# A change to a kernel

A Trainium2 kernel in raw Bass. Each change is traced through the code before it is run; then its result is given, and at the end why.

## The inputs

The reference program's inputs, by name, type and shape:

~~~text
x: float32 [8, 256, 128]
ctx_1024: float32 [8, 256, 128]
L0_attn_w_qkv: float32 [384, 128]
L0_attn_b_qkv: float32 [384]
L0_attn_w_out: float32 [128, 128]
L0_attn_b_out: float32 [128]
L0_xattn_gamma_x: float32 [128]
L0_xattn_beta_x: float32 [128]
L0_xattn_gamma_l: float32 [128]
L0_xattn_beta_l: float32 [128]
L0_xattn_Wq: float32 [128, 512]
L0_xattn_Wkv: float32 [128, 1024]
L0_xattn_Wo: float32 [512, 128]
L0_ffn_router_w: float32 [8, 128]
L0_ffn_W1: float32 [8, 128, 512]
L0_ffn_b1: float32 [8, 512]
L0_ffn_W2: float32 [8, 512, 128]
L0_ffn_b2: float32 [8, 128]
~~~

## The kernel

This version passes the check below. Parts that the changes do not touch are left out, as marked.

~~~python
import math
from contextlib import ExitStack
import numpy as np
import concourse.bass as bass
from concourse import mybir
ALU = mybir.AluOpType
ACT = mybir.ActivationFunctionType
AX = mybir.AxisListType.X
F32 = mybir.dt.float32
F16 = mybir.dt.float16
BF16 = mybir.dt.bfloat16
I32 = mybir.dt.int32
P = 128
NB, S, D = 8, 256, 128
NT = NB * S // P
NH, DH = 16, 8
XH, XD = 8, 64
INNER = XH * XD
KC = 2 * S // P
NE, FF = 8, 512
FC = FF // P
# ... lines 22 to 29 left out
def shape_constants():
    c = np.zeros((P, C_END), np.float32)
    c[:, C_ID:C_ID + P] = np.eye(P)
    half = XD // 2
# ... lines 34 to 45 left out
class Step:
    def __init__(self, t=None, r=None):
        self.t = t
        if r is None:
            self.f, self.a, self.b, self.c = t + 1, t, t - 1, t - 2
            self.F, self.A, self.B, self.C = (0 <= n < NB for n in (t + 1, t, t - 1, t - 2))
        else:
            self.f, self.a, self.b, self.c = r + 3, r + 2, r + 1, r
            self.F = self.A = self.B = self.C = True
            self.t = None
# ... lines 56 to 67 stand in the diff
        u += ["oT", "att"] * self.A + ["pT3", "o2T0", "o2T1", "xo"] * self.B
        return u
    def use(self, name):
        here = self.uses()
        at = here.index(name)
        bank = at % 2
        local = at // 2
        def rises(t):
            n = len(Step(t).uses())
            return (n + 1 - bank) // 2
        if self.t is not None:
            return bank, sum(rises(t) for t in range(-1, self.t)) + local
        before = sum(rises(t) for t in range(-1, 2))
        return bank, self.r * rises(2) + (before + local)
def each_step(engine, body):
    for t in (-1, 0, 1):
        body(Step(t))
    with engine.Fori(0, 5) as r:
        body(Step(r=r))
    for t in (7, 8, 9):
        body(Step(t))
def wait(engine, sem, value):
    if not isinstance(value, int) or value > 0:
        engine.wait_ge(sem, value)
def build(nc, x, ctx_in, wqkv, bqkv, wout, bout, gam, wq, wk, wks, wv, wo, wr, w1, b1, w2, b2, cst, sel, out):
    ctx = ExitStack()
    with ctx:
        def sb(name, shape, dt=F32):
            return ctx.enter_context(nc.sbuf_tensor(name, shape, dt))
        def pb(name, shape, dt=F32):
            return ctx.enter_context(nc.psum_tensor(name, shape, dt))
        def sem(name):
            return ctx.enter_context(nc.semaphore(name))
        xs = sb("xs", [P, NT, D])
        cx = sb("cx", [P, NT, D])
        vall = sb("vall", [P, NT, D])
        y3 = vall
        yT = cx[:, :, :].rearrange("p t d -> p (t d)")
# ... lines 106 to 110 left out
        gam_s = sb("gam_s", [P, 4])
        wq_s = sb("wq_s", [P, INNER])
        wk_s = sb("wk_s", [P, INNER])
        wks_s = sb("wks_s", [P, INNER])
        wv_s = sb("wv_s", [P, INNER])
# ... lines 116 to 132 left out
        mv2 = sb("mv2", [P, 4, 2])
        var4 = sb("var4", [P, 4])
        lv4 = sb("lv4", [P, 4])
        rs4 = sb("rs4", [P, 4])
        xn = sb("xn", [P, 2, D])
        xnT = sb("xnT", [P, S])
        qk = sb("qk", [P, 2, 2 * D])
        ss = sb("ss", [P, 2, 2, NH])
        l2 = sb("l2", [P, 2, 2, NH])
        qn = sb("qn", [P, 2, 2, D])
        sq = qn[:, :, :, :].rearrange("p k c d -> p k (c d)")
# ... lines 144 to 146 left out
        X = sb("X", [P, NH, 2, S])
        L = sb("L", [P, NH, 2, S])
        ncol = sb("ncol", [P, NH, 2])
        rcol = sb("rcol", [P, NH, 2])
        vp = sb("vp", [P, NH, 2, DH + 2])
        aoT = sb("aoT", [P, 4, S])
        den = sb("den", [P, 2, NH])
        rden = sb("rden", [P, 2, NH])
        o = sb("o", [P, 2, D])
        oT = sb("oT", [P, S])
        cn = sb("cn", [P, 2, D])
        cT = sb("cT", [P, S])
# ... lines 159 to 172 stand in the diff
        mT = sb("mT", [XH, S], BF16)
        E = sb("E", [P, 2, KC, S])
        sel_f = E[:, :, :, :].rearrange("p a b c -> p (a b c)")[0:XH, 0:XH * P]
        rpv = sb("rpv", [P, 2, 4])
        oh = sb("oh", [XD + 1, 4, S])
        o2 = sb("o2", [P, 2, INNER])
        o2T = sb("o2T", [P, 4, S])
        yn = sb("yn", [P, 2, D])
        yTs = sb("yTs", [P, S])
        Xf = X[:, :, :, :].rearrange("p a b c -> p (a b c)")
        w1_s = Xf[:, 0:NE * FF].rearrange("p (e f) -> p e f", e=NE)
        w2_s = Xf[:, NE * FF:2 * NE * FF].rearrange("p (e c d) -> p e c d", e=NE, c=FC)
# ... lines 185 to 188 left out
        G = Lf[:, 2 * NT * P:4 * NT * P].bitcast(BF16).rearrange("p (r q) -> p r q", r=4)
        o2f = o2[:, :, :].rearrange("p a b -> p (a b)")
        probs, tmp8, hot = (o2f[:, n * NT * NE:(n + 1) * NT * NE].rearrange("p (t e) -> p t e", t=NT) for n in range(3))
        hotb = o2f[:, 768:768 + NT * NE // 2].bitcast(BF16).rearrange("p (t e) -> p t e", t=NT)
        dest = o2f[:, 832:832 + NT].bitcast(I32)
        r16 = o2f[:, 848:848 + 6 * NT].rearrange("p (n t) -> p n t", n=6)
        eqd = o2f[:, 512:512 + 2 * P].rearrange("p (r q) -> p r q", r=2)
        zero = aoT[:, :, :].rearrange("p g q -> p (g q)")[:, 0:CAP]
# ... lines 197 to 204 stand in the diff
        psW = pb("psW", [P, 2, 512])
        psC = pb("psC", [P, 2, 512])
        psS = pb("psS", [P, KC, S])
        psA = pb("psA", [P, 512])
        psP = pb("psP", [P, 512])
        psAg = psA[:, :].rearrange("p (g q) -> p g q", g=2)
        psPh = psP[:, :].rearrange("p (h q) -> p h q", h=2)
        ring = [psC[:, 0, :], psC[:, 1, :], psS[:, 0:2, :].rearrange("p a b -> p (a b)"),
                psS[:, 2:4, :].rearrange("p a b -> p (a b)")]
        psR = psA[:, 0:NT * NE].rearrange("p (t e) -> p t e", t=NT)
        x_loaded, ctx_loaded, attn_w_loaded = sem("x_loaded"), sem("ctx_loaded"), sem("attn_w_loaded")
        xattn_w_loaded, exp_b_loaded, exp_w_loaded = sem("xattn_w_loaded"), sem("exp_b_loaded"), sem("exp_w_loaded")
        dve_consts = sem("dve_consts")
        x_var_ready, x_rs_ready = sem("x_var_ready"), sem("x_rs_ready")
        work_filled = [sem(f"work_filled{n}") for n in range(2)]
        work_read = [sem(f"work_read{n}") for n in range(2)]
        xn_ready, ss_ready, l2_ready, stack_ready = sem("xn_ready"), sem("ss_ready"), sem("l2_ready"), sem("stack_ready")
        cos_done, clip_done, ln_done, diff_done = sem("cos_done"), sem("clip_done"), sem("ln_done"), sem("diff_done")
        act_chain, kern_done, vp_ready, av_done = sem("act_chain"), sem("kern_done"), sem("vp_ready"), sem("av_done")
        ao_stored, o_ready, oh_stored = sem("ao_stored"), sem("o_ready"), sem("oh_stored")
# ... lines 225 to 231 stand in the diff
        zeroed, scattered = sem("zeroed"), sem("scattered")
        xin_loaded = [sem(f"xin_loaded{n}") for n in range(4)]
        xinT_filled, xinT_ready = sem("xinT_filled"), sem("xinT_ready")
        h_filled, h_stored, y_filled, y_stored = sem("h_filled"), sem("h_stored"), sem("y_filled"), sem("y_stored")
        gathered, final_ready, out_done = sem("gathered"), sem("final_ready"), sem("out_done")
        y_saved = [sem(f"y_saved{n}") for n in range(2)]
        block = ctx.enter_context(nc.Block())
        def W(s, name):
            bank, n = s.use(name)
            return bank, n, psW[:, bank, :]
        blocks = [(0, blk) for blk in range(4)] + [(e, 0) for e in range(1, NE)]
        def store_hidden(eng, m, first):
# ... lines 244 to 247 left out
            for c in range(first, FC, 2):
                eng.wait_ge(h_filled, FC * m + c + 1)
                dst, src, bias = hT[m % 2][:, c, 0:width], ring[c][:, 0:width], b1_s[:, e, c:c + 1]
                if first == 0:
                    eng.activation(dst, src, ACT.Relu, bias=bias).then_inc(h_even, 1)
                else:
                    eng.tensor_scalar(dst, src, bias, 0.0, ALU.add, ALU.max).then_inc(h_odd, 1)
        h_even, h_odd = sem("h_even"), sem("h_odd")
        ybank = [psP[:, :], psW[:, 1, :]]
        @block.sync
        def _(sp):
            sp.dma_start(xs[:, :, :], x.rearrange("(t p) d -> p t d", p=P)).then_inc(x_loaded, 16)
            for dst, src in ((cst_s, cst), (wqkv_s, wqkv), (bqkv_s, bqkv), (wout_s, wout), (bout_s, bout)):
                sp.dma_start(dst[:, :], src).then_inc(attn_w_loaded, 16)
            sp.dma_start(cx[:, :, :], ctx_in.rearrange("(t p) d -> p t d", p=P)).then_inc(ctx_loaded, 16)
            for dst, src in ((gam_s, gam), (wk_s, wk), (wks_s, wks), (wv_s, wv), (wq_s, wq), (sel_f, sel), (wr_s, wr)):
                sp.dma_start(dst if dst is sel_f else dst[:, :], src).then_inc(xattn_w_loaded, 16)
            sp.dma_start(wo_s[:, :, :], wo.rearrange("(c p) d -> p c d", p=P)).then_inc(xattn_w_loaded, 16)
            sp.dma_start(b1_s[:, :, :], b1.rearrange("p (e c) -> p e c", e=NE)).then_inc(exp_b_loaded, 16)
            sp.dma_start(b2_s[:, :], b2).then_inc(exp_b_loaded, 16)
            sp.wait_ge(dve_consts, 1)
# ... lines 269 to 290 stand in the diff
                if e > 4:
                    sp.wait_ge(xinT_filled, e - 4)
                row = (e - 1) * CAP
                sp.dma_start(xin[:, r, 0:2, :], x_slots[row:row + 2 * P, :].rearrange("(c p) d -> p c d", p=P))\
                  .then_inc(xin_loaded[r], 16)
                sp.dma_start(xin[0:CAP - 2 * P, r, 2, :], x_slots[row + 2 * P:row + CAP, :]).then_inc(xin_loaded[r], 16)
            for e in range(1, NE):
                r = e % 2
                sp.wait_ge(y_stored, 4 + e)
# ... lines 300 to 302 left out
                sp.dma_start(y_slots[row + 2 * P:row + CAP, :], yo[0:CAP - 2 * P, r, 2, :]).then_inc(y_saved[r], 16)
            out_v = out.rearrange("(t p) d -> p t d", p=P)
            for n in range(4):
                sp.wait_ge(final_ready, n + 1)
                sp.dma_start(out_v[:, 4 * n:4 * n + 4, :], xs[:, 4 * n:4 * n + 4, :]).then_inc(out_done, 16)
            sp.wait_ge(out_done, 64)
            for r in range(2):
                sp.wait_ge(y_saved[r], 32 * len(range(r or 2, NE, 2)))
            sp.wait_ge(zeroed, 16 * 7)
# ... lines 312 to 323 stand in the diff
            for t in range(NT):
                pool.indirect_dma_start(x_slots, bass.IndirectOffsetOnAxis(ap=dest[:, t:t + 1], axis=0),
                                        y3[:, t, :], None, bounds_check=SLOTS - 1, oob_is_err=False)\
                    .then_inc(scattered, 16)
            for r in range(2):
                pool.wait_ge(y_saved[r], 32 * len(range(r or 2, NE, 2)))
            pool.wait_ge(y_stored, 4)
            for t in range(NT):
                pool.indirect_dma_start(res[:, t, :], None, y_slots,
                                        bass.IndirectOffsetOnAxis(ap=dest[:, t:t + 1], axis=0),
                                        bounds_check=SLOTS - 1, oob_is_err=False).then_inc(gathered, 16)
        @block.scalar
        def _(act):
# ... lines 337 to 341 left out
            def head(s, h):
                act.wait_ge(scores_done, s.b * XH + h + 1)
                wait(act, pv_done, s.b * XH + h - 1)
                act.activation(E[:, h % 2, :, :], psS[:, :, :], ACT.Exp).then_inc(exps_done, 1)
            def store_head(s, h):
                act.wait_ge(pv_done, s.b * XH + h + 1)
                if h >= 4:
                    bank, u, _ = W(s, f"pT{h // 2 - 2}")
                    act.wait_ge(work_filled[bank], u + 1)
                act.activation(oh[:, h % 4, :], psPh[0:XD + 1, h % 2, :], ACT.Copy).then_inc(oh_stored, 1)
            def inv_std(c, var, rs, value):
                act.wait_ge(var, value)
                act.activation(lv4[:, c:c + 2], var4[:, c:c + 2], ACT.Ln)
# ... lines 355 to 367 stand in the diff
                        act.wait_ge(clip_done, s.a * 8 + 2 * g + 2)
                        act.activation(L[:, hs, :, :], X[:, hs, :, :], ACT.Ln, bias=1.0)
                        act.activation(X[:, hs, :, :], X[:, hs, :, :], ACT.Ln, bias=1.0, scale=-1.0)\
# ... lines 371 to 387 stand in the diff
                        act.wait_ge(diff_done, s.a * 4 + g + 1)
                        xg = X[:, 4 * g:4 * g + 4, :, :]
                        act.activation(xg, xg, ACT.Tanh, scale=0.25).then_inc(act_chain, 1)
                    for g in range(4):
                        act.wait_ge(act_chain, s.a * 12 + g + 1)
                        xg = X[:, 4 * g:4 * g + 4, :, :]
# ... lines 394 to 399 left out
                def kernel_value(g):
                    act.wait_ge(act_chain, s.a * 12 + 8 + g + 1)
                    xg = X[:, 4 * g:4 * g + 4, :, :]
                    act.activation(xg, xg, ACT.Exp, scale=DECAY).then_inc(kern_done, 1)
# ... lines 404 to 427 left out
        def norm_pair(dve, dst, src, mean, rs, done):
            for c in range(2):
                last = dve.tensor_scalar(dst(c), src(c), mean(c), rs(c), ALU.subtract, ALU.mult)
            last.then_inc(done, 1)
        @block.vector
        def _(dve):
            dve.memset(zero[:, :], 0.0).then_inc(dve_consts, 1)
# ... lines 435 to 450 left out
            dve.tensor_scalar(lnvar[:, :], mv[:, :, 1], LN_EPS, None, ALU.add).then_inc(x_var_ready, 1)
# ... lines 452 to 455 left out
            dve.tensor_copy(sel_s[:, :], sel_f).then_inc(dve_consts, 1)
            dve.wait_ge(x_rs_ready, 1)
            def flat(ap):
                return ap.rearrange("p a b -> p (a b)")
            def body(s):
                def filled(name):
# ... lines 462 to 467 stand in the diff
                              lambda c: lnrs[:, bass.ds(2 * s.f + c, 1)], xn_ready)
                if s.B:
# ... lines 470 to 475 stand in the diff
                if s.B:
# ... lines 477 to 548 stand in the diff
                if s.F:
                    dve.wait_ge(l2_ready, s.f + 1)
                    for kind in range(2):
                        dve.tensor_tensor(
                            qn[:, kind, :, :].rearrange("p c (h d) -> p c h d", h=NH),
                            qk[:, :, kind * D:kind * D + D].rearrange("p c (h d) -> p c h d", h=NH),
                            l2[:, :, kind, :].rearrange("p c (h a) -> p c h a", a=1).to_broadcast([P, 2, NH, DH]), ALU.mult)
                    dve.drain()
                    def twice(ap):
                        return ap.rearrange("p g (a d) -> p g a d", a=1).to_broadcast([P, 2 * NH, 2, DH])
                    for kind in range(2):
                        unit = qn[:, kind, :, :].rearrange("p c (h d) -> p (c h) d", h=NH)
                        high = stack[:, kind, :, 0:3:2, :] if kind == 0 else stack[:, kind, :, 0:2, :]
                        dve.tensor_copy(high, twice(unit))
                    dve.drain()
                    for kind in range(2):
                        unit = qn[:, kind, :, :].rearrange("p c (h d) -> p (c h) d", h=NH)
                        low = stack[:, kind, :, 1:4:2, :] if kind == 0 else stack[:, kind, :, 2:4, :]
                        last = dve.tensor_tensor(low, twice(unit), twice(stack[:, kind, :, 0, :]), ALU.subtract)
                    last.then_inc(stack_ready, 1)
                if s.B:
                    for n in range(2 * XH):
                        read, w = filled(f"mx{n}")
                        dve.tensor_reduce(out=mx[:, n % 2, n // 2:n // 2 + 1], in_=w, op=ALU.max, axis=AX).then_inc(read, 1)
                    dve.drain()
                    dve.tensor_scalar(negm[:, :, :], mx[:, :, :], -1.0, None, ALU.mult).then_inc(negm_ready, 1)
                if s.F:
                    for name, dst in (("qS", qT), ("kS", kT)):
                        read, w = filled(name)
                        dve.tensor_copy(dst[:, :, :].rearrange("p a b -> p (a b)"), w.bitcast(F16)).then_inc(read, 1)
                if s.B:
                    read, w = filled("mT")
                    dve.tensor_copy(mT[:, :], w[0:XH, :].bitcast(BF16)[:, 0:S]).then_inc(read, 1)
                def norm_heads(n):
                    read, w = filled(f"pT{n}")
                    heads = w[:, 0:4 * (XD + 1)].rearrange("p (h q d) -> p h q d", h=2, q=2)
                    dve.reciprocal(rpv[:, n % 2, :].rearrange("p (h q) -> p h q", h=2), heads[:, :, :, XD])
                    dve.drain()
                    dst = o2[:, :, 2 * n * XD:(2 * n + 2) * XD].rearrange("p q (h d) -> p h q d", h=2)
                    dve.tensor_tensor(dst, heads[:, :, :, 0:XD],
                                      rpv[:, n % 2, :].rearrange("p (h q a) -> p h q a", h=2, a=1).to_broadcast([P, 2, 2, XD]),
                                      ALU.mult).then_inc(read, 1)
                def statistics(c, sources, scale, shift, ready):
                    dve.drain()
                    for n, src in enumerate(sources):
                        dve.bn_stats(st2[:, c + n, :], src)
                    dve.drain()
                    for n in range(2):
# ... lines 597 to 616 stand in the diff
                            dve.wait_ge(cos_done, s.f * 8 + 2 * g + pair + 1)
                            dve.tensor_scalar(X[:, 4 * g + 2 * pair:4 * g + 2 * pair + 2, :, :].rearrange("p a b c -> p (a b c)"),
# ... lines 619 to 629 stand in the diff
                    norm_heads(1)
                if s.A:
                    aos = []
                    for q in range(2):
                        read, w = filled(f"ao{q}")
                        aos.append((read, w.rearrange("p (h d) -> p h d", h=NH)))
                        dve.tensor_scalar(den[:, q, :], aos[q][1][:, :, DH + 1], 1e-12, None, ALU.mult)
                    dve.drain()
                    for q in range(2):
                        dve.tensor_tensor(den[:, q, :], den[:, q, :], aos[q][1][:, :, DH], ALU.max)
# ... lines 640 to 642 left out
                    for q in range(2):
                        dve.tensor_tensor(o[:, q, :].rearrange("p (h d) -> p h d", h=NH), aos[q][1][:, :, 0:DH],
                                          rden[:, q, :].rearrange("p (h a) -> p h a", a=1).to_broadcast([P, NH, DH]),
                                          ALU.mult).then_inc(aos[q][0], 1)
# ... lines 647 to 649 left out
                if s.A:
                    read, w = filled("oT")
                    dve.tensor_copy(oT[:, :], w[:, 0:S]).then_inc(read, 1)
                    read, w = filled("att")
                    xa = xs[:, bass.ds(2 * s.a, 2), :]
                    dve.tensor_tensor(xa, xa,
                                      w[:, 0:S].rearrange("p (c d) -> p c d", c=2), ALU.add).then_inc(read, 1)
                    statistics(0, [flat(xs[:, bass.ds(2 * s.a + c, 1), :]) for c in range(2)],
                               1.0 + LN_EPS, LN_EPS * LN_EPS, x1_var_ready)
                if s.B:
                    norm_heads(3)
                    for n in range(2):
                        read, w = filled(f"o2T{n}")
                        dve.tensor_copy(o2T[:, 2 * n:2 * n + 2, :].rearrange("p a b -> p (a b)"), w).then_inc(read, 1)
                    read, w = filled("xo")
                    xo_t = xs[:, bass.ds(2 * s.b, 2), :]
                    dve.tensor_tensor(xo_t, xo_t, w[:, 0:S].rearrange("p (c d) -> p c d", c=2), ALU.add).then_inc(read, 1)
# ... lines 667 to 734 left out
            def store_inputs(m):
                e = blocks[m][0]
                dve.wait_ge(xinT_filled, e)
                if e > 2:
                    dve.wait_ge(h_filled, FC * (m - 1))
# ... lines 740 to 761 left out
            for n in range(4):
                dve.wait_ge(gathered, 16 * NT) if n == 0 else None
                dve.tensor_tensor(xs[:, 4 * n:4 * n + 4, :], xs[:, 4 * n:4 * n + 4, :],
                                  res[:, 4 * n:4 * n + 4, :], ALU.add).then_inc(final_ready, 1)
        @block.tensor
        def _(pe):
            pe.wait_ge(attn_w_loaded, 80)
            pe.wait_ge(dve_consts, 2)
            def body(s):
                def fill(name):
                    bank, u, w = W(s, name)
                    wait(pe, work_read[bank], u)
                    return work_filled[bank], w
                def stored(name):
                    bank, u, _ = W(s, name)
                    pe.wait_ge(work_read[bank], u + 1)
                def turn(name, src, ready, value):
                    pe.wait_ge(ready, value)
                    full, w = fill(name)
# ... lines 781 to 790 stand in the diff
                        if c == 0:
                            stored("xnT")
# ... lines 793 to 798 stand in the diff
                            stored("ctxT")
# ... lines 800 to 826 stand in the diff
                        mm = pe.matmul(w[:, c * NE:(c + 1) * NE], yTs[:, c * P:(c + 1) * P], wr_s[:, :],
# ... lines 828 to 838 stand in the diff
                        full, w = fill(name)
                        wv_ = w.bitcast(F16).rearrange("p (g c t) -> p g c t", g=4, c=2)
                        for g in range(4):
                            for c in range(2):
                                src = stack[:, kind, c * NH + 4 * g:c * NH + 4 * g + 4, :, :].rearrange("p h s d -> p (h s d)")
                                mm = pe.transpose(wv_[:, g, c, :], src, id16[:, :])
                        mm.then_inc(full, 1)
                if s.B:
                    pe.wait_ge(negm_ready, s.b + 1)
                    full, w = fill("mT")
                    for c in range(2):
                        mm = pe.transpose(w[0:XH, :].bitcast(BF16)[:, c * P:(c + 1) * P], negm[:, c, :], idb[:, :])
                    mm.then_inc(full, 1)
                def scores(h):
# ... lines 853 to 863 stand in the diff
                    pe.wait_ge(exps_done, s.b * XH + h + 1)
                    wait(pe, oh_stored, s.b * XH + h)
                    for c in range(KC):
                        mm = pe.matmul(psPh[0:XD + 1, h % 2, :], V[:, c, h, :], E[:, h % 2, c, :],
                                       start=(c == 0), stop=(c == KC - 1))
                    mm.then_inc(pv_done, 1)
                def attention(g):
                    pe.wait_ge(vp_ready, s.a * 4 + g + 1)
                    wait(pe, ao_stored, s.a * 4 + g - 1)
                    for c in range(2):
                        for j in range(4):
                            h = 4 * g + j
                            mm = pe.matmul(psAg[32 * j:32 * j + DH + 2, g % 2, :], vp[:, h, c, :], X[:, h, c, :],
                                           start=(c == 0), stop=(c == 1), tile_position=(0, 32 * j))
                    mm.then_inc(av_done, 1)
                def cosines(g, pair):
                    if g == 0 and pair == 0:
                        stored("kS")
                    wait(pe, clip_done, s.f * 8 + 2 * g + pair)
                    for c in range(2):
                        for m in range(2):
                            j = 2 * pair + m
                            rows = slice(32 * j, 32 * j + 32)
                            mm = pe.matmul(psC[:, m, c * S:(c + 1) * S], kT[rows, g, c * P:(c + 1) * P], qT[rows, g, :],
# ... lines 888 to 894 stand in the diff
                    full, w = fill(f"pT{n}")
                    for m in range(2):
                        for q in range(2):
                            at = (2 * m + q) * (XD + 1)
                            mm = pe.transpose(w[:, at:at + XD + 1], oh[:, (2 * n + m) % 4, q * P:(q + 1) * P],
                                              ident[0:XD + 1, 0:XD + 1])
                    mm.then_inc(full, 1)
                for g in range(4):
                    if s.A:
# ... lines 904 to 916 left out
                if s.A:
                    pe.wait_ge(ao_stored, s.a * 4 + 4)
                    for q in range(2):
                        full, w = fill(f"ao{q}")
                        for g in range(4):
                            mm = pe.transpose(w[:, g * P:(g + 1) * P], aoT[:, g, q * P:(q + 1) * P], ident)
                        mm.then_inc(full, 1)
# ... lines 924 to 1075 left out
~~~

## The check

Each version is built for the chip and then run in the instruction-level simulator with its race detector on. The run must end, and the outputs must be finite and agree with the reference within bounds. A version can fail by a data race, a semaphore race, a deadlock, NaN or inf, wrong values, a read of memory that it has not written, or a refusal by the build. The simulator fills memory that was never written with NaN and refuses most reads of bytes that still belong to an earlier tile.

## Change 1, to the kernel above

~~~diff
--- before.py
+++ after.py
@@ -56,12 +56,9 @@
             self.r = r
     def uses(self):
         u = []
-        u += ["xnT"] * self.F + ["ctxT"] * self.B
-        u += [f"qkv{c}" for c in range(2)] * self.F
-        u += [f"kx{n}" for n in range(4)] * self.B + [f"v{n}" for n in range(2)] * self.B
-        u += ["yT"] * self.C + ["latT"] * self.B
-        u += ["v2", "v3", "q0", "q1", "kl0", "kl1"] * self.B
-        u += ["logits"] * self.C
+        u += ["latT"] * self.B + ["xnT"] * self.F + ["ctxT", "q0", "q1"] * self.B
+        u += ["qkv0", "qkv1"] * self.F + ["kl0", "kl1", "kx0", "kx1", "kx2", "kx3"] * self.B
+        u += ["yT", "logits"] * self.C
         u += [f"mx{n}" for n in range(2 * XH)] * self.B
         u += ["qS", "kS"] * self.F + ["mT"] * self.B
         u += ["pT0", "pT1"] * self.B + ["ao0", "ao1"] * self.A + ["pT2"] * self.B
@@ -159,14 +156,10 @@
         ln = sb("ln", [P, 2, D])
         lT = sb("lT", [P, S])
         kcs = sb("kcs", [P, 4, 2, S])
-        k1 = sb("k1", [P, 4, 2 * S], F16)
-        k2 = sb("k2", [P, 4, 2 * S], F16)
-        q1 = sb("q1", [P, 4, S], F16)
-        q2 = sb("q2", [P, 4, S], F16)
-        KS = sb("KS", [P, XH, 2 * S], F16)
-        QQ = sb("QQ", [P, 2, XH, S], F16)
-        Q1 = QQ[:, 0]
-        Q2 = QQ[:, 1]
+        kf = sb("kf", [P, 4, 2 * S])
+        qf = sb("qf", [P, 4, S])
+        kb = sb("kb", [P, 4, 2 * S], BF16)
+        qb = sb("qb", [P, 4, S], BF16)
         V = sb("V", [P, KC, XH, XD + 1])
         mx = sb("mx", [P, 2, XH])
         negm = sb("negm", [P, 2, XH], BF16)
@@ -197,8 +190,7 @@
         zb = sb("zb", [P, P], BF16)
         xin = E[:, :, :, :].rearrange("p a b c -> p (a b c)")[:, 0:4 * 3 * D].rearrange("p (r c d) -> p r c d", r=4, c=3)
         xinT = kcs[:, :, :, :].rearrange("p a b c -> p (a b c)")[:, 0:2 * CAP].rearrange("p (r s) -> p r s", r=2)
-        hT = [KS[:, :, :].rearrange("p a b -> p (a b)").bitcast(F32).rearrange("p (c s) -> p c s", c=FC),
-              QQ[:, :, :, :].rearrange("p k a b -> p (k a b)").bitcast(F32).rearrange("p (c s) -> p c s", c=FC)]
+        hT = [kf, sb("hT1", [P, FC, 2 * S])]
         yo = o2T[:, :, :].rearrange("p a b -> p (a b)")[:, 0:2 * 3 * D].rearrange("p (r c d) -> p r c d", r=2, c=3)
         x_slots = nc.dram_tensor("x_slots", (SLOTS, D), F32, kind="Internal").ap()
         y_slots = nc.dram_tensor("y_slots", (SLOTS, D), F32, kind="Internal").ap()
@@ -225,7 +217,8 @@
         x1_var_ready, x1_rs_ready = sem("x1_var_ready"), sem("x1_rs_ready")
         x2_var_ready, x2_rs_ready = sem("x2_var_ready"), sem("x2_rs_ready")
         cn_ready, ln_ready, yn_ready = sem("cn_ready"), sem("ln_ready"), sem("yn_ready")
-        split_ready, stacked = sem("split_ready"), sem("stacked")
+        qf_ready, kl_ready, kx_ready, kqb_ready = sem("qf_ready"), sem("kl_ready"), sem("kx_ready"), sem("kqb_ready")
+        v_filled, v_stored = sem("v_filled"), sem("v_stored")
         negm_ready, scores_done, exps_done, pv_done = sem("negm_ready"), sem("scores_done"), sem("exps_done"), sem("pv_done")
         lg_sub, lg_exp, pbc_ready, prow_filled, prow_ready = sem("lg_sub"), sem("lg_exp"), sem("pbc_ready"), sem("prow_filled"), sem("prow_ready")
         g_ready, g_used, rank_done, dest_ready = sem("g_ready"), sem("g_used"), sem("rank_done"), sem("dest_ready")
@@ -269,22 +262,9 @@
             for n in range(NE - 1):
                 rows = x_slots[n * CAP:(n + 1) * CAP, :].rearrange("a d -> (a d)").rearrange("(p f) -> p f", p=P)
                 sp.dma_start(rows, zero[:, :]).then_inc(zeroed, 16)
-            def body(s):
-                if s.t == 8:
-                    sp.wait_ge(av_done, 4 * NB)
-                    sp.dma_start(w1_s, w1.rearrange("e p f -> p e f")).then_inc(exp_w_loaded, 16)
-                    sp.dma_start(w2_s, w2.rearrange("e (c p) d -> p e c d", p=P)).then_inc(exp_w_loaded, 16)
-                if not s.B:
-                    return
-                sp.wait_ge(split_ready, s.b + 1)
-                wait(sp, scores_done, s.b * XH)
-                for dst, low, high in ((KS[:, :, :], k1, k2), (Q1, q1, q1), (Q2, q2, q2)):
-                    heads = dst.rearrange("p (c two) n -> p two c n", two=2)
-                    for two in range(2):
-                        for half, src in ((0, low), (1, high)):
-                            sp.dma_start(heads[64 * half:64 * half + 64, two], src[64 * two:64 * two + 64, :, :])\
-                              .then_inc(stacked, 16)
-            each_step(sp, body)
+            sp.wait_ge(av_done, 4 * NB)
+            sp.dma_start(w1_s, w1.rearrange("e p f -> p e f")).then_inc(exp_w_loaded, 16)
+            sp.dma_start(w2_s, w2.rearrange("e (c p) d -> p e c d", p=P)).then_inc(exp_w_loaded, 16)
             sp.wait_ge(scattered, 16 * NT)
             for e in range(1, NE):
                 r = (e - 1) % 4
@@ -312,12 +292,22 @@
         @block.gpsimd
         def _(pool):
             def body(s):
-                if not s.A:
-                    return
+                def round_heads(dst, src, ready):
+                    pool.wait_ge(ready, s.b + 1)
+                    pool.wait_ge(dve_consts, 1)
+                    pool.tensor_scalar(dst, src, 1.0, None, ALU.mult).then_inc(kqb_ready, 1)
                 for g in range(4):
-                    pool.wait_ge(ln_done, s.a * 4 + g + 1)
-                    pool.tensor_tensor(X[:, 4 * g:4 * g + 4, :, :], X[:, 4 * g:4 * g + 4, :, :],
-                                       L[:, 4 * g:4 * g + 4, :, :], ALU.subtract).then_inc(diff_done, 1)
+                    if s.A:
+                        pool.wait_ge(ln_done, s.a * 4 + g + 1)
+                        pool.tensor_tensor(X[:, 4 * g:4 * g + 4, :, :], X[:, 4 * g:4 * g + 4, :, :],
+                                           L[:, 4 * g:4 * g + 4, :, :], ALU.subtract).then_inc(diff_done, 1)
+                    if s.B and g == 0:
+                        round_heads(qb[:, :, :], qf[:, :, :], qf_ready)
+                        round_heads(kb[:, :, S:2 * S], kf[:, :, S:2 * S], kl_ready)
+                    if s.B and g == 1:
+                        pool.wait_ge(kx_ready, s.b + 1)
+                        pool.tensor_tensor(kf[:, :, 0:S], kcs[:, :, 0, :], kcs[:, :, 1, :], ALU.add)
+                        round_heads(kb[:, :, 0:S], kf[:, :, 0:S], kx_ready)
             each_step(pool, body)
             pool.wait_ge(dest_ready, 1)
             pool.wait_ge(zeroed, 16 * 7)
@@ -355,13 +345,13 @@
                 act.drain()
                 act.activation(rs4[:, c:c + 2], lv4[:, c:c + 2], ACT.Exp, scale=-0.5).then_inc(rs, 1)
             def body(s):
-                def value_tile(n):
-                    bank, u, w = W(s, f"v{n}")
+                def value_tiles(n):
                     if n == 0:
                         wait(act, pv_done, s.b * XH)
-                    act.wait_ge(work_filled[bank], u + 1)
-                    act.activation(V[:, n, :, 0:XD], w.rearrange("p (h d) -> p h d", h=XH), ACT.Copy)\
-                       .then_inc(work_read[bank], 1)
+                    act.wait_ge(v_filled, 2 * s.b + n + 1)
+                    act.activation(V[:, 2 - 2 * n:4 - 2 * n, :, 0:XD],
+                                   psS[:, :, :].rearrange("p (t c) (h d) -> p t (c h) d", t=2, d=XD), ACT.Copy)\
+                       .then_inc(v_stored, 1)
                 for g in range(4):
                     if s.A:
                         hs = slice(4 * g, 4 * g + 4)
@@ -371,17 +361,13 @@
                            .then_inc(ln_done, 1)
                     if g == 0 and s.C:
                         inv_std(2, x2_var_ready, x2_rs_ready, s.c + 1)
-                    if g == 1 and s.B:
-                        value_tile(0)
-                        value_tile(1)
+                    if g < 2 and s.B:
+                        value_tiles(g)
                     if g == 1 and s.F:
                         act.wait_ge(ss_ready, s.f + 1)
                         act.activation(l2[:, :, :, :], ss[:, :, :, :], ACT.Ln)
                         act.drain()
                         act.activation(l2[:, :, :, :], l2[:, :, :, :], ACT.Exp, scale=-0.5).then_inc(l2_ready, 1)
-                    if g == 2 and s.B:
-                        value_tile(2)
-                        value_tile(3)
                 if s.A:
                     act.preload_act_table_set(TA_TABLE)
                     for g in range(4):
@@ -462,6 +448,10 @@
                     bank, u, w = W(s, name)
                     dve.wait_ge(work_filled[bank], u + 1)
                     return work_read[bank], w
+                if s.B:
+                    dve.wait_ge(x1_rs_ready, s.b + 1)
+                    norm_pair(dve, lambda c: ln[:, c, :], lambda c: flat(xs[:, bass.ds(2 * s.b + c, 1), :]),
+                              lambda c: mv2[:, c, 0:1], lambda c: rs4[:, c:c + 1], ln_ready)
                 if s.F:
                     norm_pair(dve, lambda c: xn[:, c, :], lambda c: flat(xs[:, bass.ds(2 * s.f + c, 1), :]),
                               lambda c: flat(mv[:, bass.ds(2 * s.f + c, 1), 0:1]),
@@ -470,6 +460,9 @@
                     norm_pair(dve, lambda c: cn[:, c, :], lambda c: flat(cx[:, bass.ds(2 * s.b + c, 1), :]),
                               lambda c: flat(mv[:, bass.ds(NT + 2 * s.b + c, 1), 0:1]),
                               lambda c: lnrs[:, bass.ds(NT + 2 * s.b + c, 1)], cn_ready)
+                    read, w = filled("latT")
+                    dve.tensor_scalar(lT[:, :], w[:, 0:S], gam_s[:, 2:3], gam_s[:, 3:4], ALU.mult, ALU.add)\
+                       .then_inc(read, 1)
                 if s.F:
                     read, w = filled("xnT")
                     dve.tensor_copy(xnT[:, :], w[:, 0:S]).then_inc(read, 1)
@@ -477,72 +470,45 @@
                     read, w = filled("ctxT")
                     dve.tensor_scalar(cT[:, :], w[:, 0:S], gam_s[:, 0:1], gam_s[:, 1:2], ALU.mult, ALU.add)\
                        .then_inc(read, 1)
+                    for n in range(2):
+                        read, w = filled(f"q{n}")
+                        dve.tensor_scalar(qf[:, 2 * n:2 * n + 2, :].rearrange("p a b -> p (a b)"), w,
+                                          XD ** -0.5, None, ALU.mult).then_inc(read, 1)
+                    dve.drain().then_inc(qf_ready, 1)
                 if s.F:
                     for c in range(2):
                         read, w = filled(f"qkv{c}")
                         dve.tensor_tensor(qk[:, c, :], w[:, 0:2 * D], bqkv_s[:, 0:2 * D], ALU.add)
                         dve.tensor_tensor(flat(vall[:, bass.ds(2 * s.f + c, 1), :]), w[:, 2 * D:3 * D],
                                           bqkv_s[:, 2 * D:3 * D], ALU.add).then_inc(read, 1)
-                    dve.drain()
-                    dve.tensor_tensor(sq[:, :, :], qk[:, :, :], qk[:, :, :], ALU.mult)
-                    dve.drain()
-                    dve.tensor_reduce(out=ss[:, :, :, :].rearrange("p c k h -> p (c k h)"),
-                                      in_=sq[:, :, :].rearrange("p c (g d) -> p (c g) d", d=DH), op=ALU.add, axis=AX)
-                    dve.drain()
-                    dve.tensor_scalar(ss[:, :, :, :], ss[:, :, :, :], 1e-24, None, ALU.max).then_inc(ss_ready, 1)
-                if s.B:
+                if s.B:
+                    for n in range(2):
+                        read, w = filled(f"kl{n}")
+                        dve.tensor_copy(kf[:, 2 * n:2 * n + 2, S:2 * S], w.rearrange("p (a b) -> p a b", a=2))\
+                           .then_inc(read, 1)
+                    dve.drain().then_inc(kl_ready, 1)
                     for n in range(4):
                         read, w = filled(f"kx{n}")
                         dve.tensor_tensor(kcs[:, n, :, :].rearrange("p a b -> p (a b)"), w, rope, ALU.mult)\
                            .then_inc(read, 1)
+                    dve.drain().then_inc(kx_ready, 1)
+                if s.F:
+                    dve.drain()
+                    dve.tensor_tensor(sq, qk[:, :, :], qk[:, :, :], ALU.mult)
+                    dve.drain()
+                    dve.tensor_reduce(out=ss[:, :, :, :].rearrange("p c k h -> p (c k h)"),
+                                      in_=sq.rearrange("p c (g d) -> p (c g) d", d=DH), op=ALU.add, axis=AX)
+                    dve.drain()
+                    dve.tensor_scalar(ss[:, :, :, :], ss[:, :, :, :], 1e-24, None, ALU.max).then_inc(ss_ready, 1)
                 if s.C:
                     dve.wait_ge(x2_rs_ready, s.c + 1)
-                    for c in range(2):
-                        dve.tensor_scalar(yn[:, c, :], flat(xs[:, bass.ds(2 * s.c + c, 1), :]), mv2[:, 2 + c, 0:1],
-                                          rs4[:, 2 + c:3 + c], ALU.subtract, ALU.mult)
-                    last = dve.tensor_scalar(flat(y3[:, bass.ds(2 * s.c, 1), :]), flat(xs[:, bass.ds(2 * s.c, 1), :]),
-                                             mv2[:, 2, 0:1], rs4[:, 2:3], ALU.subtract, ALU.mult)
-                    last.then_inc(yn_ready, 1)
-                    dve.tensor_scalar(flat(y3[:, bass.ds(2 * s.c + 1, 1), :]), flat(xs[:, bass.ds(2 * s.c + 1, 1), :]),
-                                      mv2[:, 3, 0:1], rs4[:, 3:4], ALU.subtract, ALU.mult)
-                if s.B:
-                    dve.wait_ge(x1_rs_ready, s.b + 1)
-                    norm_pair(dve, lambda c: ln[:, c, :], lambda c: flat(xs[:, bass.ds(2 * s.b + c, 1), :]),
-                              lambda c: mv2[:, c, 0:1], lambda c: rs4[:, c:c + 1], ln_ready)
-                if s.B:
-                    dve.drain()
-                    dve.tensor_tensor(kcs[:, :, 0, :], kcs[:, :, 0, :], kcs[:, :, 1, :], ALU.add)
-                    wait(dve, stacked, s.b * 192)
-                if s.C:
+                    norm_pair(dve, lambda c: yn[:, c, :], lambda c: flat(xs[:, bass.ds(2 * s.c + c, 1), :]),
+                              lambda c: mv2[:, 2 + c, 0:1], lambda c: rs4[:, 2 + c:3 + c], yn_ready)
+                    dve.drain()
+                    dve.tensor_copy(y3[:, bass.ds(2 * s.c, 2), :], yn[:, :, :])
                     read, w = filled("yT")
-                    dve.tensor_copy(yT[:, bass.ds(s.c * S, S)], w[:, 0:S])
-                    dve.tensor_copy(yTs[:, :], w[:, 0:S]).then_inc(read, 1)
-                if s.B:
-                    read, w = filled("latT")
-                    dve.tensor_scalar(lT[:, :], w[:, 0:S], gam_s[:, 2:3], gam_s[:, 3:4], ALU.mult, ALU.add)\
-                       .then_inc(read, 1)
-                    dve.drain()
-                    dve.tensor_copy(k1[:, :, 0:S], kcs[:, :, 0, :])
-                    dve.drain()
-                    dve.tensor_tensor(k2[:, :, 0:S], kcs[:, :, 0, :], k1[:, :, 0:S], ALU.subtract)
-                    qs = [filled(f"q{n}") for n in range(2)]
-                    for n, (read, w) in enumerate(qs):
-                        dve.tensor_scalar(q1[:, 2 * n:2 * n + 2, :].rearrange("p a b -> p (a b)"), w,
-                                          XD ** -0.5, None, ALU.mult)
-                    dve.drain()
-                    for n, (read, w) in enumerate(qs):
-                        dve.scalar_tensor_tensor(q2[:, 2 * n:2 * n + 2, :].rearrange("p a b -> p (a b)"), w,
-                                                 XD ** -0.5, q1[:, 2 * n:2 * n + 2, :].rearrange("p a b -> p (a b)"),
-                                                 ALU.mult, ALU.subtract).then_inc(read, 1)
-                    ks = [filled(f"kl{n}") for n in range(2)]
-                    for n, (read, w) in enumerate(ks):
-                        dve.tensor_copy(k1[:, 2 * n:2 * n + 2, S:2 * S], w.rearrange("p (a b) -> p a b", a=2))
-                    dve.drain()
-                    for n, (read, w) in enumerate(ks):
-                        dve.tensor_tensor(k2[:, 2 * n:2 * n + 2, S:2 * S], w.rearrange("p (a b) -> p a b", a=2),
-                                          k1[:, 2 * n:2 * n + 2, S:2 * S], ALU.subtract).then_inc(read, 1)
-                    dve.drain().then_inc(split_ready, 1)
-                if s.C:
+                    dve.tensor_copy(yTs[:, :], w[:, 0:S])
+                    dve.tensor_copy(yT[:, bass.ds(s.c * S, S)], w[:, 0:S]).then_inc(read, 1)
                     read, w = filled("logits")
                     dve.tensor_copy(lgs[:, bass.ds(2 * s.c, 2), :], w[:, 0:2 * NE].rearrange("p (c e) -> p c e", c=2))\
                        .then_inc(read, 1)
@@ -597,20 +563,29 @@
                         dve.bn_aggr(mv2[:, c + n, :], st2[:, c + n, :])
                     dve.drain()
                     dve.tensor_scalar(var4[:, c:c + 2], mv2[:, c:c + 2, 1], scale, shift, ALU.mult, ALU.add).then_inc(ready, 1)
+                def values_over_sums(g):
+                    hs = slice(4 * g, 4 * g + 4)
+                    dve.wait_ge(kern_done, s.a * 4 + g + 1)
+                    dve.tensor_reduce(out=ncol[:, hs, :], in_=X[:, hs, :, :], op=ALU.add, axis=AX)
+                    dve.drain()
+                    dve.reciprocal(rcol[:, hs, :], ncol[:, hs, :])
+                    dve.drain()
+                    for c in range(2):
+                        dve.tensor_tensor(vp[:, hs, c, 0:DH],
+                                          vall[:, bass.ds(2 * s.a + c, 1), 32 * g:32 * g + 32]
+                                          .rearrange("p a (h d) -> p (a h) d", h=4),
+                                          rcol[:, hs, c:c + 1].to_broadcast([P, 4, DH]), ALU.mult)
+                    dve.tensor_copy(vp[:, hs, :, DH], rcol[:, hs, :]).then_inc(vp_ready, 1)
+                if s.A:
+                    values_over_sums(0)
                 for g in range(4):
-                    hs = slice(4 * g, 4 * g + 4)
                     if s.A:
-                        dve.wait_ge(kern_done, s.a * 4 + g + 1)
-                        dve.tensor_reduce(out=ncol[:, hs, :], in_=X[:, hs, :, :], op=ALU.add, axis=AX)
-                        dve.drain()
-                        dve.reciprocal(rcol[:, hs, :], ncol[:, hs, :])
-                        dve.drain()
-                        for c in range(2):
-                            dve.tensor_tensor(vp[:, hs, c, 0:DH],
-                                              vall[:, bass.ds(2 * s.a + c, 1), 32 * g:32 * g + 32]
-                                              .rearrange("p a (h d) -> p (a h) d", h=4),
-                                              rcol[:, hs, c:c + 1].to_broadcast([P, 4, DH]), ALU.mult)
-                        dve.tensor_copy(vp[:, hs, :, DH], rcol[:, hs, :]).then_inc(vp_ready, 1)
+                        if g < 3:
+                            values_over_sums(g + 1)
+                        if s.t == 0 and g == 0:
+                            dve.wait_ge(zeroed, 16 * 7)
+                        dve.wait_ge(av_done, s.a * 4 + g + 1)
+                        dve.tensor_copy(aoT[:, g, :], psAg[:, g % 2, :]).then_inc(ao_stored, 1)
                     if s.F:
                         wait(dve, av_done, s.f * 4 + g - 3)
                         for pair in range(2):
@@ -619,11 +594,6 @@
                                               psC[:, :, :].rearrange("p a b -> p (a b)"),
                                               float(np.float32(-1.0 + CLIP)), float(np.float32(1.0 - CLIP)),
                                               ALU.max, ALU.min).then_inc(clip_done, 1)
-                    if s.A:
-                        if s.t == 0 and g == 0:
-                            dve.wait_ge(zeroed, 16 * 7)
-                        dve.wait_ge(av_done, s.a * 4 + g + 1)
-                        dve.tensor_copy(aoT[:, g, :], psAg[:, g % 2, :]).then_inc(ao_stored, 1)
                     if s.B and g == 2:
                         norm_heads(0)
                 if s.B:
@@ -781,10 +751,32 @@
                     for c in range(2):
                         mm = pe.transpose(w[:, c * P:(c + 1) * P], src[:, c, :], ident)
                     mm.then_inc(full, 1)
+                def values(n, src):
+                    if n == 0:
+                        wait(pe, exps_done, s.b * XH)
+                    else:
+                        pe.wait_ge(v_stored, 2 * s.b + 1)
+                    for c in range(2):
+                        mm = pe.matmul(psS[:, 2 * c:2 * c + 2, :].rearrange("p a b -> p (a b)"),
+                                       src[:, c * P:(c + 1) * P], wv_s[:, :], start=True, stop=True)
+                    mm.then_inc(v_filled, 1)
+                if s.B:
+                    turn("latT", ln, ln_ready, s.b + 1)
                 if s.F:
                     turn("xnT", xn, xn_ready, s.f + 1)
                 if s.B:
                     turn("ctxT", cn, cn_ready, s.b + 1)
+                def keys_or_queries(name, weights):
+                    for n in range(2):
+                        full, w = fill(f"{name}{n}")
+                        for m in range(2):
+                            c = 2 * n + m
+                            mm = pe.matmul(w[:, m * S:(m + 1) * S], weights[:, c * P:(c + 1) * P], lT[:, :],
+                                           start=True, stop=True)
+                        mm.then_inc(full, 1)
+                if s.B:
+                    stored("latT")
+                    keys_or_queries("q", wq_s)
                 if s.F:
                     for c in range(2):
                         full, w = fill(f"qkv{c}")
@@ -793,6 +785,8 @@
                         pe.matmul(w[:, 0:3 * D], xnT[:, c * P:(c + 1) * P], wqkv_s[:, :], start=True, stop=True)\
                           .then_inc(full, 1)
                 if s.B:
+                    keys_or_queries("kl", wk_s)
+                    values(0, lT)
                     for n in range(4):
                         full, w = fill(f"kx{n}")
                         if n == 0:
@@ -800,27 +794,8 @@
                         pe.matmul(w[:, 0:S], wk_s[:, n * P:(n + 1) * P], cT[:, :], start=True, stop=True)
                         pe.matmul(w[:, S:2 * S], wks_s[:, n * P:(n + 1) * P], cT[:, :], start=True, stop=True)\
                           .then_inc(full, 1)
-                    for n in range(2):
-                        full, w = fill(f"v{n}")
-                        pe.matmul(w, cT[:, n * P:(n + 1) * P], wv_s[:, :], start=True, stop=True).then_inc(full, 1)
                 if s.C:
                     turn("yT", yn, yn_ready, s.c + 1)
-                if s.B:
-                    turn("latT", ln, ln_ready, s.b + 1)
-                    for n in range(2):
-                        full, w = fill(f"v{2 + n}")
-                        if n == 0:
-                            stored("latT")
-                        pe.matmul(w, lT[:, n * P:(n + 1) * P], wv_s[:, :], start=True, stop=True).then_inc(full, 1)
-                    for name, weights in (("q", wq_s), ("kl", wk_s)):
-                        for n in range(2):
-                            full, w = fill(f"{name}{n}")
-                            for m in range(2):
-                                c = 2 * n + m
-                                mm = pe.matmul(w[:, m * S:(m + 1) * S], weights[:, c * P:(c + 1) * P], lT[:, :],
-                                               start=True, stop=True)
-                            mm.then_inc(full, 1)
-                if s.C:
                     full, w = fill("logits")
                     stored("yT")
                     for c in range(2):
@@ -828,11 +803,15 @@
                                        start=True, stop=True)
                     mm.then_inc(full, 1)
                 if s.B:
-                    pe.wait_ge(stacked, (s.b + 1) * 192)
+                    values(1, cT)
+                if s.B:
+                    pe.wait_ge(kqb_ready, 3 * s.b + 3)
                     for n in range(2 * XH):
                         h, c = n // 2, n % 2
+                        rows = slice(XD * (h % 2), XD * (h % 2) + XD)
                         full, w = fill(f"mx{n}")
-                        pe.matmul(w, Q1[:, h, c * P:(c + 1) * P], KS[:, h, :], start=True, stop=True).then_inc(full, 1)
+                        pe.matmul(w, qb[rows, h // 2, c * P:(c + 1) * P], kb[rows, h // 2, :], start=True, stop=True)\
+                          .then_inc(full, 1)
                 if s.F:
                     pe.wait_ge(stack_ready, s.f + 1)
                     for kind, name in enumerate(("qS", "kS")):
@@ -853,11 +832,10 @@
                     wait(pe, exps_done, s.b * XH + h)
                     if h == 0:
                         stored("mT")
+                    rows = slice(XD * (h % 2), XD * (h % 2) + XD)
                     for c in range(KC):
                         dst = psS[:, c, :]
-                        keys = KS[:, h, c * P:(c + 1) * P]
-                        pe.matmul(dst, keys, Q1[:, h, :], start=True, stop=False)
-                        pe.matmul(dst, keys, Q2[:, h, :], start=False, stop=False)
+                        pe.matmul(dst, kf[rows, h // 2, c * P:(c + 1) * P], qf[rows, h // 2, :], start=True, stop=False)
                         mm = pe.matmul(dst, sel_s[:, h * P:(h + 1) * P], mT[:, :], start=False, stop=True)
                     mm.then_inc(scores_done, 1)
                 def weighted(h):
@@ -888,7 +866,7 @@
                                            start=True, stop=True)
                     mm.then_inc(cos_done, 1)
                 if s.B:
-                    stored("v3")
+                    pe.wait_ge(v_stored, 2 * s.b + 2)
                     scores(0)
                 def turn_heads(n):
                     pe.wait_ge(oh_stored, s.b * XH + 2 * n + 2)
~~~

### Trace

1. Hunks in order.
- `uses()`: new order of psW fills. v0 to v3 are gone.
- Buffers: k1, k2, q1, q2, KS and QQ go. kf, qf (fp32) and kb, qb (BF16) come.
- hT becomes `[kf, sb("hT1", ...)]`.
- Semaphores: split_ready and stacked go. qf_ready, kl_ready, kx_ready, kqb_ready, v_filled and v_stored come.
- SP: the per-step stacking DMAs go. The w1/w2 load is hoisted after `av_done`.
- Pool: a kcs sum and three roundings are added.
- ACT: value tiles are read from psS, two at a time, at g=0 and g=1.
- DVE: ln is first; q, kl, kx and yn are reordered; `values_over_sums` runs one group ahead; the aoT copy precedes the clips.
- PE: new order, `values` into psS, 64-row mx and scores operands.

2. Does the psW order agree on all engines? A full step lists latT(0), xnT(1), ctxT(2), q0(3), q1(4), qkv0(5), qkv1(6), kl0(7), kl1(8), kx0-3(9-12), yT(13), logits(14), mx0(15). PE issues turn latT, xnT, ctxT, then q, qkv, kl, kx, yT, logits, mx. DVE evacuates in that same sequence. At t=-1 the list starts with xnT, qkv0, qkv1. At t=9 it is yT on bank 0 and logits on bank 1. In the loop, `self.r * rises(2) + (before + local)` counts the new list by itself. No visible user of a v name remains, because `stored("v3")` became a v_stored wait.

3. Shapes and space. kf is 8192 bytes, qf 4096, kb 4096, qb 2048 and hT1 8192, in all 26624. The removed tensors took 4096+4096+2048+2048+8192+8192 = 28672. The total shrinks. Old hT views were [P,4,512] fp32, and kf and hT1 have that same shape.

4. Query and latent path. DVE writes qf from q0 and q1, then `dve.drain().then_inc(qf_ready, 1)`. kf[S:2S] is closed the same way by kl_ready. Could DVE overwrite qf while the previous step's scores read it? It waits for q0's fill, which PE issues after the previous scores, and the Trainium skill's TensorE page states that matmuls complete in program order. The same fill protects kf, and qb/kb are protected through qf_ready and kl_ready. lT and cT are rewritten only after DVE has consumed mx fills that follow `values(0, lT)` and `values(1, cT)`.

5. Context keys. DVE writes kcs[n] for four kx fills, drains and raises kx_ready. Pool waits `s.b + 1`, then writes kf[:, :, 0:S] and reads it back at once in `round_heads(kb[:, :, 0:S], kf[:, :, 0:S], kx_ready)`. No drain stands between; the waits on kx_ready and dve_consts do not name the sum's completion. Is this a race? Both instructions cover partitions 0-127 elementwise, so core k reads only partitions 16k to 16k+15, which it wrote itself. The skill's "GPSIMD Engine Reference" says a core starts the next instruction after finishing its own share, and demands a wait where a different core wrote the partitions. That case is absent. The page does not promise in so many words that the core's own writes have landed, so some risk stays open.

6. kqb_ready counts. Three increments per b: the first trip reaches 3, b=1 reaches 6, b=7 reaches 24. PE waits `3 * s.b + 3`. All come from Pool, so no mixed sources meet the wait. The third follows the kf sum, so scores also read a finished kf.

7. Operands for Pool's roundings: fp32 SBUF in, BF16 SBUF out, no PSUM. The dve_consts wait of 1 is met by the first memset.

8. Values in psS. `values(0, lT)` waits `exps_done >= 8b` and writes two whole banks; v_filled becomes 2b+1. ACT waits pv_done 8b and v_filled 2b+1, and copies to V[2:4]. PE waits v_stored 2b+1, then writes ctx values; ACT copies them to V[0:2], and scores(0) waits 2b+2. The view `p (t c) (h d) -> p t (c h) d` gives [P,2,8,64], with c stride 256 = 4·64, so it merges. Latents occupy key chunks 2 and 3 in both kf and V, which is consistent.

9. Cycle between engines? Take t=3. ACT g=0 needs clip_done from step 2, x2_var from step 2, then v_filled from PE. PE reaches values(0) after DVE evacuates q and qkv, none needing ACT of this step. x1_rs is raised in an earlier step, since no inv_std for it appears in the visible part of ACT's body and the old v2 needed it by g=2. DVE's yn needs x2_rs, issued before value_tiles(0). Pool g=0 and g=1 need ln_done 13-k style values from ACT's first two groups; correction: with a=3 they are 13 and 14. The ln pass for g=1 precedes value_tiles(1). PE's mx then gets kqb_ready. This closes.

10. DVE group loop. The copy waits `s.a * 4 + g + 1`; the clips wait `s.f * 4 + g - 3`, which with f=a+1 is the same number. So moving the copy forward adds no new av_done demand. `values_over_sums(g + 1)` before the clips does demand kern_done one group earlier. ACT's calls of kernel_value are among the left-out lines, so whether a head stands between them cannot be decided here. DVE does not overwrite X of group g+1 until the clips of that group.

11. Row tiles. mx reads rows 0:64 or 64:128; n=2 returns to the bank of n=0 only after work_read. Scores of odd h use rows 64:128 for kf and rows 0:8 for sel_s/mT into the same psS bank. The skill's PSUM page warns about different row tiles of one tiling mode writing one bank together. Here K=64 and K=8 imply different modes, a case the Trainium skill does not say raises it. This remains a risk, not a proven collision.

12. Numbers. Scores are now fp32 kf·qf, and bf16 is used only for the max. The same negm reaches every key through sel_s, so it cancels against the sum row in V. Accuracy does not fall visibly.

13. Tail. SP waits `av_done` 32 before overwriting X, which covers attention's last reads. hT[0]=kf is first written after h_filled, behind all scores on PE. aoT keeps `zeroed` at t=0 before its first copy. yn is drained before y3 copies it.

14. Weighing. No printed line proves a fault. The riskiest new access is Pool's read of kf[:, :, 0:S] right after its own sum, closed by same-core partition ownership; next come the odd-head row tiles, then the earlier kern_done demand. The forecast is that the version passes, with a data race as the chief alternative.

Verdict before the run: it passes the check (chance of passing: 62 in 100).

### Result

The version failed with a data race.

~~~text
RaceCondition: Single-core race (core 0)
READ(kf) without proper synchronization with prior op WRITE(kf) which is Pool instruction #14, but this READ is only synchronized with Pool instructions through #9.
Prior Instruction I-152 :  PL TensorTensor wait:S[kx_ready]>=1 out=[dt.float32@kf_set:[[2048, 128], [512, 4], [1, 256]]] in=[dt.float32@kcs_set:[[2048, 128], [512, 4], [1, 256]], dt.float32@kcs_set+256:[[2048, 128], [512, 4], [1, 256]]] op=AluOpType.add 
Current Instruction I-155 :  PL TensorScalarPtr wait:S[dve_consts]>=1 out=[dt.bfloat16@kb_set:[[2048, 128], [512, 4], [1, 256]]] in=[dt.float32@kf_set:[[2048, 128], [512, 4], [1, 256]], 1] op0=AluOpType.mult reverse0=False op1=AluOpType.bypass reverse1=False apply_transpose=False is_tensor_scalar_addr=False is_scalar_tensor_tensor=False is_tensor_tensor_scan=False negate_second_output=False  update:S[kqb_ready]++1
~~~

## Trying a fix

Step 5 names this pair: I-152 writes `kf[:, :, 0:S]`, I-155 reads it. The write is Pool #14; the read is synchronized only through #9, since `kx_ready` and `dve_consts` count DVE's work. Core ownership does not supply completion. The repair makes the sum's own increment the rounding's wait.

~~~diff
--- before.py
+++ after.py
@@ -220,4 +220,5 @@
         qf_ready, kl_ready, kx_ready, kqb_ready = sem("qf_ready"), sem("kl_ready"), sem("kx_ready"), sem("kqb_ready")
         v_filled, v_stored = sem("v_filled"), sem("v_stored")
+        kx_summed = sem("kx_summed")
         negm_ready, scores_done, exps_done, pv_done = sem("negm_ready"), sem("scores_done"), sem("exps_done"), sem("pv_done")
         lg_sub, lg_exp, pbc_ready, prow_filled, prow_ready = sem("lg_sub"), sem("lg_exp"), sem("pbc_ready"), sem("prow_filled"), sem("prow_ready")
@@ -307,6 +308,6 @@
                     if s.B and g == 1:
                         pool.wait_ge(kx_ready, s.b + 1)
-                        pool.tensor_tensor(kf[:, :, 0:S], kcs[:, :, 0, :], kcs[:, :, 1, :], ALU.add)
-                        round_heads(kb[:, :, 0:S], kf[:, :, 0:S], kx_ready)
+                        pool.tensor_tensor(kf[:, :, 0:S], kcs[:, :, 0, :], kcs[:, :, 1, :], ALU.add).then_inc(kx_summed, 1)
+                        round_heads(kb[:, :, 0:S], kf[:, :, 0:S], kx_summed)
             each_step(pool, body)
             pool.wait_ge(dest_ready, 1)
~~~

The sum raises `kx_summed` once per b and `round_heads` waits for `s.b + 1`, so each read follows its own write. `kqb_ready` still rises three times, and its third rise covers the sum for PE's scores. No buffer grows. The first race may have hidden another fault: the odd-head row tiles in one psS bank, or the earlier `kern_done` demand. Those remain the main risks, but passing is likelier. Chance of passing: 77 in 100.

The patched version failed with a data race.

~~~text
PsumBankConflict: PSUM bank conflict (core 0): PE WRITE(psA) and the earlier DVE READ(psA) both use PSUM bank 6, partitions 0-31, and nothing orders them: the earlier instruction is DVE instruction #916 and engine PE is only synchronized with DVE instructions through #915. Two engines may not access one 2048-byte PSUM bank within the same 32-partition quadrant at the same time, reads included and whether or not their bytes overlap (here partitions 0-127 on DVE and 0-9 on PE): the bank is one single-ported RAM per partition and the hardware does not arbitrate. On trn2 the NEFF runs to completion and NRT reports TRAINIUM_NC_ERROR_TYPE_PSUM_COLLISION (NRT_EXEC_COMPLETED_WITH_ERR, code 1004), a colliding read can return corrupted data and a colliding Activation or DVE write is mostly dropped; measured for every pairing of a PE write, an Activation read or write and a DVE read or write in one block, clean across quadrants and across banks. Order the two with a semaphore wait, or put them on different banks. (neuron-cc's scheduler fences such pairs, in a pass concourse does not run; Tile s
~~~

### A second try, on top of the first

The first fault is gone; a second one that it hid now shows. The message, cut after "Tile s", sets a PE write on partitions 0-9 against DVE read #916; PE knows DVE through #915. `attention` writes `DH + 2` = 10 rows. The read is `tensor_copy(aoT[:, g, :], psAg[:, g % 2, :])`. Both `psAg` halves share bank 6, yet `attention(g)` waits only for `s.a * 4 + g - 1`, leaving copy g-1 uncounted. Before, `vp_ready` for g rose after that copy. Change 1 calls `values_over_sums(g + 1)` first, so #915 can be its last copy and #916 the bank read. Every earlier copy must be counted: `s.a * 4 + g`. Waiting in PE keeps the new DVE order. The `psPh`, `psC` and `psS` writers already wait for all earlier readers.

~~~diff
--- before.py
+++ after.py
@@ -849,5 +849,5 @@
                 def attention(g):
                     pe.wait_ge(vp_ready, s.a * 4 + g + 1)
-                    wait(pe, ao_stored, s.a * 4 + g - 1)
+                    wait(pe, ao_stored, s.a * 4 + g)
                     for c in range(2):
                         for j in range(4):
~~~

With `s.a * 4 + g`, the copy of group g-1 has finished before `attention(g)` writes bank 6. No cycle arises: that copy needs `av_done` from `attention(g - 1)`, already issued, and follows `values_over_sums(g)`, which `attention(g)` needs anyway. At t=0, g=0 the value is 0; the later `zeroed` wait rests on SP's DMAs. No space is added. The odd-head row tiles and left-out tail lines could still hold a third fault, but passing is likelier. Chance of passing: 78 in 100.

The patched version passed the check.

The passing run confirms that the two patches together satisfy the check; the second message had already shown the first fault gone. The patched version was not run on a chip. Both patches add real order. The second gives up the overlap of `attention(g)` with the aoT copy of group g-1. Another place is DVE: the copy could precede `values_over_sums(g + 1)`, at the cost of that part of the change.

## Why change 1 failed

The deciding rule comes from the first message: this checker does not take program order on Pool as ordering a read behind an earlier write. The old kernel did the sum on DVE, with `dve.drain()` before `k1` read it. For a chip the matter is unclear: both instructions start at partition 0 and work elementwise, so each Q7 core reads what it wrote, while "GPSIMD Engine Reference" demands a wait where a different core wrote. The checker is the stricter of the two.

The second message gives the other rule: a PE write and a DVE read of one PSUM bank and quadrant need an order, even on different bytes.

The trace in hindsight. Step 5 found the pair and asked the right question, then let same-core ownership close it, as step 14 repeats. It assumed that the checker shares that exemption. The code showed a sum with no `then_inc`, no drain, and only older waits, so step 14's "No printed line proves a fault" was false for this check.

Step 10 compared the waits of the copy and the clips on DVE, but not PE's wait on `ao_stored`. It missed that a `vp_ready` raised after the previous copy had been covering the shared bank. The gap likely opens at t=7, where no cosines or clips intervene; PE's loop order is left out, so this stays a guess.

Step 11's row-tile question remains in the patched version, whose simulator pass settles nothing about a chip.

To carry over. When a producer moves onto Pool beside its consumer, look for a drain or a wait on the producer's own completion, since this checker accepts neither program order nor an older semaphore. When a DVE increment moves ahead of a PSUM copy, recheck every PE wait that relied on their order, going by bank and quadrant and not by bytes.
